# A change to a kernel

A Trainium2 kernel in raw Bass. Each change is traced through the code before it is run; then its result is given, and at the end why.

## The inputs

The reference program's inputs, by name, type and shape:

~~~text
x: float32 [8, 256, 256]
ctx_2048: float32 [8, 64, 256]
mask_Bx1xSxS2_ff0: float32 [8, 1, 256, 64]
mask_BxS2_ik0: int32 [8, 64]
L0_xattn_Wq: float32 [256, 256]
L0_xattn_bq: float32 [256]
L0_xattn_Wk: float32 [256, 64]
L0_xattn_bk: float32 [64]
L0_xattn_Wv: float32 [256, 64]
L0_xattn_bv: float32 [64]
L0_xattn_Wo: float32 [256, 256]
L0_xattn_bo: float32 [256]
L0_xattn_gamma: float32 [256]
L0_xattn_beta: float32 [256]
L1_xattn_q_w: float32 [256, 256]
L1_xattn_q_b: float32 [256]
L1_xattn_kv_w: float32 [256, 512]
L1_xattn_kv_b: float32 [512]
L1_xattn_out_w: float32 [256, 256]
L1_xattn_out_b: float32 [256]
L1_xattn_postnorm_w: float32 [256]
L1_xattn_mlp_w1: float32 [256, 1024]
L1_xattn_mlp_b1: float32 [1024]
L1_xattn_mlp_w2: float32 [1024, 256]
L1_xattn_mlp_b2: float32 [256]
L2_xattn_w_q: float32 [256, 256]
L2_xattn_w_k: float32 [256, 256]
L2_xattn_w_v: float32 [256, 256]
L2_xattn_w_o: float32 [256, 256]
L2_xattn_alpha: float32 []
L3_xattn_ln1_scale: float32 [256]
L3_xattn_ln1_offset: float32 [256]
L3_xattn_wq1: float32 [256, 2048]
L3_xattn_bq1: float32 [2048]
L3_xattn_wk1: float32 [256, 2048]
L3_xattn_bk1: float32 [2048]
L3_xattn_wv1: float32 [256, 2048]
L3_xattn_bv1: float32 [2048]
L3_xattn_wo1: float32 [2048, 256]
L3_xattn_bo1: float32 [256]
L3_xattn_bias_k1: float32 [1, 1, 16, 128]
L3_xattn_bias_v1: float32 [1, 1, 16, 128]
L3_xattn_ln2_scale: float32 [256]
L3_xattn_ln2_offset: float32 [256]
L3_xattn_wq2: float32 [256, 2048]
L3_xattn_bq2: float32 [2048]
L3_xattn_wk2: float32 [256, 2048]
L3_xattn_bk2: float32 [2048]
L3_xattn_wv2: float32 [256, 2048]
L3_xattn_bv2: float32 [2048]
L3_xattn_wo2: float32 [2048, 256]
L3_xattn_bo2: float32 [256]
L3_xattn_bias_k2: float32 [1, 1, 16, 128]
L3_xattn_bias_v2: float32 [1, 1, 16, 128]
L3_xattn_ln_mlp_scale: float32 [256]
L3_xattn_ln_mlp_offset: float32 [256]
L3_xattn_w_fc1: float32 [256, 1024]
L3_xattn_b_fc1: float32 [1024]
L3_xattn_w_fc2: float32 [1024, 256]
L3_xattn_b_fc2: float32 [256]
~~~

## The kernel

This version passes the check below. Parts that the changes do not touch are left out, as marked.

~~~python
from contextlib import ExitStack
import numpy as np
import concourse.bass as bass
from concourse import mybir
F32 = mybir.dt.float32
I32 = mybir.dt.int32
F32R = mybir.dt.float32r
BF16 = mybir.dt.bfloat16
ALU = mybir.AluOpType
ACT = mybir.ActivationFunctionType
X = mybir.AxisListType.X
PARTS = ((0, 0), (0, 1), (1, 0))
STACKED = ((0, 0), (0, 1), (1, 0), (1, 1), (0, 2), (2, 0))
STACK = len(STACKED)
STACK_DMAS = 2 * STACK
MASK_ROW = STACK * 16
MAX_ROW = MASK_ROW + 1
STACK_ROWS = MAX_ROW + 2
P = 128
D = 256
KT = D // P
B = 8
S = 256
SC = 64
QT_B = S // P
NQ = B * QT_B
T = B * S
# ... lines 28 to 32 left out
H1, D1 = 16, 16
QUADS, PIECES, UNITS = H1 // 4, 5, 2 * H1
KEYS1 = S + SC
# ... lines 36 to 38 left out
F = 1024
FT = F // P
CH = 512
NCH = T // CH
QC = CH // P
# ... lines 44 to 63 left out
class Steps:
    def __init__(self, sem, name, steps):
        self.sem, self.steps, self.per, self.k = sem(name), list(steps), len(steps), 0
        assert len(set(self.steps)) == self.per, name
    def now(self, i, step):
        return (i + 1) * self.per + (self.steps.index(step) + 1)
    def prev(self, i, step):
        return i * self.per + (self.steps.index(step) + 1)
    def end(self, iterations):
        return (iterations + 1) * self.per
    def did(self, step):
        assert self.steps[self.k % self.per] == step, (step, self.steps[self.k % self.per])
        self.k += 1
        return 1
class Tally:
    def __init__(self, sem, name, per, owned):
        self.sem, self.per, self.seed = sem(name), per, per + 1
        owned.append(self)
    def at(self, i, k=0):
        return i * self.per + (k + 1 + self.seed)
    def end(self, iterations):
        return self.at(iterations, -1)
class LaterTally(Tally):
    def __init__(self, earlier, iterations, per):
        self.sem, self.per, self.seed = earlier.sem, per, earlier.end(iterations)
# ... lines 89 to 93 left out
def build(nc, io, out):
    ctx = ExitStack()
    with ctx:
        def sem(name):
            return ctx.enter_context(nc.semaphore(name))
        def sb(name, shape, dt=F32, where=ctx):
            return where.enter_context(nc.sbuf_tensor(name, shape, dt))
# ... lines 101 to 124 left out
        early = ExitStack()
# ... lines 126 to 130 left out
        mask1 = sb("mask1", [P, B * SC], where=attn01)
# ... lines 132 to 148 left out
        y0 = sb("y0", [P, D], where=l0)
        st0 = sb("st0", [P, 6], where=l0)
        mv0 = [sb(f"mv0_{t}", [P, 4], where=l0) for t in range(2)]
        xn0 = [sb(f"xn0_{t}", [P, D], where=l0) for t in range(2)]
        xg0 = sb("xg0", [P, D], where=l0)
        l0.close()
        l1 = ExitStack()
        stack = lambda name, t, keys: sb(f"{name}1_{t}", [STACK_ROWS, H1, keys], BF16, where=l1)
        qs1, ks1 = ([stack(name, t, keys) for t in (1, 2)] for name, keys in (("qs", S), ("ks", KEYS1)))
        pT1 = [[sb(f"pT1_{t}_{r}", [P, 2 * S], where=l1) for r in range(PIECES)] for t in range(2)]
        vt1 = [sb(f"vt1_{t}", [P, 3, H1, 2 * D1], where=l1) for t in range(2)]
        oT1 = sb("oT1", [P, QUADS, S], where=l1)
        ao1 = sb("ao1", [P, QT_B, D], where=l1)
# ... lines 162 to 172 stand in the diff
        l1p = ExitStack()
        tc1 = sb("tc1", [P, KT, C], where=l1p)
        pc1 = sb("pc1", [P, 3, KT, C], BF16, where=l1p)
        l1p.close()
        mp1 = sb("mp1", [QT_B * H1, 2, P], BF16, where=l1)
        y1 = sb("y1", [P, QT_B, D], where=l1)
# ... lines 179 to 195 left out
        m1 = mlp_tiles(1, xT[:, 0, :].rearrange("p (k f) -> p k f", k=KT), xT[:, 1, :].rearrange("p (f d) -> p f d", f=FT), mlp1)
# ... lines 197 to 257 left out
        ppe = Steps(sem, "prep_pe", ["k0", "v0", "v1"])
        pdv = Steps(sem, "prep_dve", ["ones", "k0", "v0", "m1", "v1"])
# ... lines 260 to 265 left out
        E0 = tallies("l0_pe", own_pe, q=1, scores=4, turned_a=4, turned_b=4, values=4, heads=4, heads_turned=2, projected=2, normed_turned=2)
        A0 = tallies("l0_act", own_act, q_high=1, heads_out=4, weights=4, high=4, heads_turned=2, normed_turned=2)
        D0t = tallies("l0_dve", own_dve, q_low=1, masked=4, maxima=4, inverse=2, heads=2, sums=2, stats=2,
                      mean=2, eps=2, normed=2)
        G0s = tallies("l0_pool", own_pool, k_high=1, k_low=1, shifted=4, root=2, scaled=2, rows=2, bias=2)
        E1 = tallies("l1_pe", own_pe, k_ctx=1, q=1, k=1, v=1, scores=UNITS, max_turned=1, pieces=QUADS * PIECES, heads=QUADS,
                     heads_back=2, heads_turned=1, projected=1, normed_turned=1)
        A1 = tallies("l1_act", own_act, q=1, k=1, q_high=1, k_high=1, v=1, max_high=1, weights=QUADS * PIECES, heads=QUADS,
                     heads_turned=1, normed_turned=1, k_ctx=1, k_ctx_high=1)
        D1t = tallies("l1_dve", own_dve, maxima=UNITS, max_low=1, inverse=2, heads=2, sums=1, squares=2,
                      mean=1, normed=1)
        G1 = tallies("l1_pool", own_pool, k_ctx_rest=1, k_ctx_mid=1, k_ctx_low=1, rows=2, values_zero=2, values_ones=2, q_rest=1, k_rest=1, q_mid=1, k_mid=1, q_low=1, k_low=1, values=1,
                     mask=1, bias=1, root=1)
        dma_part = [sem(f"stored_parts_{t}") for t in range(2)]
# ... lines 280 to 286 stand in the diff
        EM = [mlp_counts(E1, B, up=("scores", FT), down=("heads", QC), turned=("heads_back", QC))]
        AM = [mlp_counts(A1, B, gelu=("weights", FT), h_high=("heads", FT), xc=("heads_turned", QC), wa_high=("q_high", 4))]
        DM = [mlp_counts(D1t, B, h_low=("maxima", FT), wa_low=("inverse", 4), wb_high=("squares", 4), x_high=("sums", 1),
                         stats=("heads", QC), mean=("mean", QC), eps=("normed", QC), normed=("max_low", QC))]
        DM[0].update(mlp_counts(G1, B, first=("k_ctx_rest", QC), rows=("k_ctx_mid", QC)))
        GM = [mlp_counts(G1, B, x_low=("q_low", 1), wb_low=("k_low", 4), root=("root", QC), xb=("bias", QC))]
        for of, steps in ((EM, dict(up=FT, down=QC, turned=QC)), (AM, dict(gelu=FT, h_high=FT, xc=QC, wa_high=4)),
                          (DM, dict(h_low=FT, wa_low=4, wb_high=4, x_high=1, stats=QC, mean=QC, eps=QC, normed=QC, first=QC, rows=QC)),
                          (GM, dict(x_low=1, wb_low=4, root=QC, xb=QC))):
# ... lines 296 to 330 left out
        def settle(eng):
            eng.nop(nofuse=True)
# ... lines 333 to 348 left out
        SLOT = ("U U k h K U U V U U Q U q U P U P U N U P U n P U P U B0 U P U B1 b0 U P P U V b1 U P U P P U P U T U t P U P P "
                "U U J h h U P U V j U U W w P U U P r m V M P P h").split()
        assert [SLOT.count(x) for x in "UPVh"] == [UNITS, QUADS * PIECES, QUADS, QUADS]
        OF_BATCH = dict(U=1, P=0, Q=3, K=3, W=1, T=-1, J=-1, N=-2, M=1, q=3, k=3, w=1, t=-1, j=-1, n=-2, m=1, r=-1,
# ... lines 353 to 362 stand in the diff
                        out.append((step, quad // QUADS, quad % QUADS))
                elif in_range(n + OF_BATCH[step]) and not (step in "QKqk" and n + OF_BATCH[step] < EARLY):
                    out.append((step, n + OF_BATCH[step], k))
            return out
# ... lines 367 to 379 left out
        def _(sp):
# ... lines 381 to 384 left out
            sp.dma_start(xT[:, :, 0:S], io["xT"][:, :, 0:S]).then_inc(dma_xT0, 16)
            sp.dma_start(w1[:, :], io["w1"]).then_inc(dma_w1, 16)
            sp.dma_start(xT[:, :, S:T], io["xT"][:, :, S:T]).then_inc(dma_xT, 16)
            sp.dma_start(xr[:, :, :], x_rows).then_inc(dma_x, 16)
            sp.dma_start(alpha[:, :], io["alpha"].partition_broadcast(P)).then_inc(dma_rowv, 16)
            sp.dma_start(row1[:, :, :], io["rows"][0:len(ROWS) - 3, :].partition_broadcast(P)).then_inc(dma_rowv, 16)
            sp.dma_start(row3[:, :, :], io["rows"][len(ROWS) - 3:, :].partition_broadcast(P)).then_inc(dma_rowv, 16)
            def wait(t, i, k=0):
                sp.wait_ge(t.sem, t.at(i, k))
# ... lines 394 to 402 stand in the diff
                    sp.dma_start(d[i, :, :, 0:S].rearrange("c p n -> p c n"),
                                 pt1[kind][i % 2][:, :, :, :].rearrange("p c k n -> p (c k) n")).then_inc(dma_part[i % 2], 16)
            def store_ctx1():
                wait(G1["k_ctx_low"], 0)
                for n in range(3 * KT):
                    sp.dma_start(k_parts[:, n, :, S:KEYS1].rearrange("b p n -> p b n"),
                                 pc1[:, n // KT, n % KT, :].rearrange("p (b n) -> p b n", b=B)
                                 ).then_inc(dma_part_ctx, 16)
            def load1(i):
                if i >= 3:
                    wait(E1["pieces"], i - 3, -1 + QUADS * PIECES)
# ... lines 414 to 416 left out
                for n, (a, b) in enumerate(STACKED):
                    rows = slice(n * D1, (n + 1) * D1)
                    for o, d, c in ((qs1, q_parts, a), (ks1, k_parts, b)):
                        sp.dma_start(o[i % 3][rows, :, :].rearrange("d h n -> d (h n)"),
                                     d[i, KT * c:KT * (c + 1), :, :].rearrange("k (d h) n -> (k d) (h n)", h=H1)).then_inc(dma_stack[i % 3], 16)
            def load_maxima1(i):
                wait(A1["max_high"], i)
# ... lines 424 to 429 left out
            wait(G1["rows"], 0, 1)
# ... lines 431 to 480 left out
        def _(pe):
# ... lines 482 to 502 left out
            def wait(t, i, k=0):
                pe.wait_ge(t.sem, t.at(i, k))
# ... lines 505 to 554 left out
                last.then_inc(E0["heads"].sem, 1)
            def normed_turned0(i, c):
                wait(D0t["normed"], i, c)
                if c == 0 and i + 2 < B:
                    wait(D0t["q_low"], i + 2)
                for kt in range(KT):
                    last = tr(ps[:, 7, kt * P:(kt + 1) * P], xn0[c][:, kt * P:(kt + 1) * P], ident)
                last.then_inc(E0["normed_turned"].sem, 1)
            def heads_turned0(i, c):
                wait(D0t["heads"], i, c)
                wait(A0["normed_turned"], i, c - 1)
                if i == c == 0:
                    wait(D0t["q_low"], 1)
                for kt in range(KT):
                    last = tr(ps[:, 7, kt * P:(kt + 1) * P], ao0[:, kt * P:(kt + 1) * P], ident)
                last.then_inc(E0["heads_turned"].sem, 1)
            def projected0(i, c):
                wait(A0["heads_turned"], i, c)
                for kt in range(KT):
                    last = mm(ps[:, 7, 0:D], aoT0[:, kt, :], wt(w0, W0, "wo")[:, kt, :], start=kt == 0, stop=kt == KT - 1)
                last.then_inc(E0["projected"].sem, 1)
            def project1(i, name, bank):
                for half in range(2):
                    for kt in range(KT):
                        x = xT[:, kt, i * S:(i + 1) * S]
                        lhs, rhs = ((x[:, half * P:(half + 1) * P], wt(w1, W1, "wv")[:, kt, :]) if name == "v" else
                                    (wt(w1, W1, "w" + name)[:, kt, half * P:(half + 1) * P], x))
                        last = mm(ps[:, bank, half * S:(half + 1) * S], lhs, rhs, start=kt == 0, stop=kt == KT - 1)
                last.then_inc(E1[name].sem, 1)
            def early1(i):
# ... lines 585 to 600 stand in the diff
                        wait(D0t["q_low"], 0)
                        pe.wait_ge(dma_xT, 16)
                    elif i:
                        wait(D0t["sums"], i - 2, 0)
# ... lines 605 to 609 left out
                elif step == "T":
                    if i == k == 0:
                        wait(A1["k_ctx"], 0)
                        pe.wait_ge(pdv.sem, pdv.now(0, "v0"))
                    turn0(i, k)
                elif step == "V":
# ... lines 616 to 635 stand in the diff
                    pe.wait_ge(pdv.sem, pdv.now(0, "v1"))
                h, t = u // 2, u % 2
                mm(ps[:, u % 2, 0:KEYS1], qs1[i % 3][0:MASK_ROW + 1, h, t * P:(t + 1) * P], ks1[i % 3][0:MASK_ROW + 1, h, :],
                   start=True, stop=True).then_inc(E1["scores"].sem, 1)
            def piece1(i, p):
                g, r = p // PIECES, p % PIECES
                if p == 0:
                    pe.wait_ge(dma_max, 64 * (i + 1))
                    if i == 0:
                        pe.wait_ge(pdv.sem, pdv.now(0, "v1"))
                wait(A1["weights"], i, p - 3)
# ... lines 647 to 656 left out
                last.then_inc(E1["pieces"].sem, 1)
            def values1(i, g):
                pT = pT1[(QUADS * i + g) % 2]
                wait(A1["heads"], i, g - 1)
                wait(A1["weights"], i, g * PIECES + 4)
                if g == 0:
                    wait(G1["values"], i)
                    wait(A1["v"], i)
# ... lines 665 to 669 left out
                last.then_inc(E1["heads"].sem, 1)
            def heads_back1(i, t):
                wait(A1["heads"], i, QUADS - 1)
                for g in range(QUADS):
                    last = tr(ps[:, 6 + t, g * P:(g + 1) * P], oT1[:, g, t * P:(t + 1) * P], ident)
                last.then_inc(E1["heads_back"].sem, 1)
            def turn_rows1(step, rows, bank):
# ... lines 677 to 679 left out
                last.then_inc(E1[step].sem, 1)
            def projected1(i):
                wait(A1["heads_turned"], i)
# ... lines 683 to 685 left out
                                  start=kt == 0, stop=kt == KT - 1)
                last.then_inc(E1["projected"].sem, 1)
            def maxima_turned1(i):
                wait(A1["v"], i)
# ... lines 690 to 697 stand in the diff
                        unit1(i, k)
                    elif move == "P":
                        piece1(i, k)
                    elif move == "V":
                        values1(i, k)
                    elif move == "Q":
                        if in_range(n):
                            wait(D1t["max_low"], n)
                        elif in_range(n + 2):
# ... lines 707 to 712 stand in the diff
                            wait(A1["k"], n + 2)
                        project1(i, "k", 6)
                    elif move == "N":
                        if in_range(n + 3):
                            wait(A1["q"], n + 3)
# ... lines 718 to 721 left out
                    elif move == "B0":
                        if in_range(n + 3):
                            wait(A1["k"], n + 3)
# ... lines 725 to 727 left out
                    elif move == "B1":
                        if in_range(n - 2):
                            wait(A1["normed_turned"], n - 2)
                        else:
                            wait(A1["q"], n + 3)
                        heads_back1(i, 1)
                    elif move == "T":
                        wait(D1t["heads"], i, 1)
                        turn_rows1("heads_turned", ao1, 6)
                    elif move == "W":
                        if in_range(n - 1):
                            wait(D1t["heads"], n - 1, 1)
# ... lines 740 to 746 left out
            def mlp_turn(i, t, bank=None):
                wait(DM[1]["normed"], i, t)
                wait(AM[1]["xc"], i, t - (2 if bank is None else 1))
                bank = 6 + t % 2 if bank is None else bank
                for kt in range(KT):
                    last = tr(ps[:, bank, kt * P:(kt + 1) * P], hnm[t % 2][:, kt * P:(kt + 1) * P], ident)
                last.then_inc(EM[1]["turned"].sem, 1)
# ... lines 754 to 768 left out
            def move2(move, k):
# ... lines 770 to 809 left out
                elif move == "T":
# ... lines 811 to 813 left out
                    tr(ps[0:SC, 0, 0:P], p2[k % 2][:, :], ident).then_inc(E2["weights_turned"].sem, 1)
                elif move == "O":
                    wait(A2["weights_turned"], k)
                    wait(D2["rows"], k - 1)
                    mm(ps[:, 1, 0:D], pT2[k % 2][:, :], v2[:, k // QT_B, :], start=True, stop=True).then_inc(E2["out"].sem, 1)
            def mlp_down(m, w, i, first):
                tiles = (first, first + 1)
                for t in tiles:
                    wait(DM[m]["rows"], i, t - QC)
# ... lines 823 to 837 left out
            def mlp_products(m, w):
                for i in range(NCH):
                    for f in range(FT):
                        mlp_up(m, w, i, f)
# ... lines 842 to 849 stand in the diff
            pe.wait_ge(D1t["normed"].sem, D1t["normed"].end(B))
            mlp_products(0, m1)
            for h in range(STEPS2):
                for move, k in step2(NCH, h):
# ... lines 854 to 921 left out
                def wait(t, i, k):
                    pe.wait_ge(t.sem, t.at(i, k + a * B * t.per))
# ... lines 924 to 930 left out
                    last.then_inc(E3["normed"].sem, 1)
# ... lines 932 to 1002 left out
                    pe.wait_ge(D3t["rows"].sem, attn_end(D3t["rows"], 0))
# ... lines 1004 to 1014 left out
        def _(act):
# ... lines 1016 to 1021 left out
            def wait(t, i, k=0):
                act.wait_ge(t.sem, t.at(i, k))
# ... lines 1024 to 1040 left out
            def own1(i, kind, bank):
                wait(E1[kind], i)
                if i:
                    wait(G1[f"{kind}_low"], i - 1)
                for mt in range(KT):
                    last = copy(t1[kind][:, mt, :], ps[:, bank, mt * S:(mt + 1) * S], bias=pvec(f"L1_b{kind}", mt))
                last.then_inc(A1[kind].sem, 1)
                wait(A1[kind], i)
                if i >= 2:
                    act.wait_ge(dma_part[i % 2], 32 * (i // 2))
                copy(pt1[kind][i % 2][:, 0, :, :], t1[kind][:, :, :]).then_inc(A1[f"{kind}_high"].sem, 1)
# ... lines 1052 to 1054 left out
            def turned0(i, u):
                wait(E0["values"], i, u - 2)
                for half, name in ((0, "a"), (1, "b")):
                    wait(E0[f"turned_{name}"], i, u)
                    last = copy(pT0[u % 2][:, 4 * half:4 * half + 4, :], ps[:, 4 + half, :].rearrange("p (k n) -> p k n", k=4))
                last.then_inc(A0["high"].sem, 1)
            def heads_out0(i, u):
                wait(E0["values"], i, u)
                wait(E0["heads"], i, u - 2)
                copy(oT0[u % 2][:, :], ps[:, 5, 0:2 * P]).then_inc(A0["heads_out"].sem, 1)
            def normed_columns0(i, c):
                wait(E0["normed_turned"], i, c)
# ... lines 1067 to 1069 left out
                last.then_inc(A0["normed_turned"].sem, 1)
            def heads_columns0(i, c):
                wait(E0["heads_turned"], i, c)
                wait(E0["projected"], i, c - 1)
                for kt in range(KT):
                    last = copy(aoT0[:, kt, :], ps[:, 7, kt * P:(kt + 1) * P], bias=pvec("L0_bv", kt))
                last.then_inc(A0["heads_turned"].sem, 1)
            for step, i, k in steps0("Q1 O0 C1 N-2 H-1 O1 E2 C2 E3 O2 N-1 C3 H0 E4 O3 E5 C4"):
# ... lines 1078 to 1080 left out
                        keys_ctx1()
                elif step == "C":
                    turned0(i, k)
                elif step == "E":
# ... lines 1085 to 1097 stand in the diff
                wait(E1["pieces"], i, p)
                if quad >= 2:
                    wait(E1["heads"], i, g - 2)
                exp(pT1[quad % 2][r][:, :], ps[:, 2 + (QUADS * PIECES * i + p) % 3, :], scale=SCALE1).then_inc(A1["weights"].sem, 1)
            def heads1(i, g):
                wait(E1["heads"], i, g)
                if i and g == 0:
                    wait(E1["heads_back"], i - 1, 1)
                copy(oT1[:, g, :], ps[:, 5, 0:S]).then_inc(A1["heads"].sem, 1)
            def columns1(step, i, bank, o, **scaled):
                wait(E1[step], i)
                for kt in range(KT):
                    last = copy(o(kt), ps[:, bank, kt * S:(kt + 1) * S], **{name: pvec(v, kt) for name, v in scaled.items()})
                last.then_inc(A1[step].sem, 1)
            def values1(i):
                wait(E1["v"], i)
                if i >= 2:
                    wait(E1["heads"], i - 2, QUADS - 1)
                if i == 0:
                    wait(G1["values_ones"], 0, 1)
                copy(vt1[i % 2][:, 0:2, :, 0:D1], ps[:, 7, :].rearrange("p (t h d) -> p t h d", t=QT_B, h=H1)
                     ).then_inc(A1["v"].sem, 1)
            def maxima_high1(i):
                wait(E1["max_turned"], i)
# ... lines 1122 to 1129 stand in the diff
                        weights1(i, k)
                    elif move == "h":
                        heads1(i, k)
                    elif move == "q":
                        own1(i, "q", 7)
                    elif move == "k":
                        own1(i, "k", 6)
                    elif move == "n":
                        columns1("normed_turned", i, 7, lambda kt: nT[:, kt, i * S:(i + 1) * S], scale="L1_norm")
                    elif move == "t":
                        if i:
# ... lines 1141 to 1146 stand in the diff
            def mlp_columns(i, t, bank=None):
                wait(EM[1]["turned"], i, t)
                wait(GM[1]["x_low"], i - 1)
                for kt in range(KT):
                    last = copy(xc3[:, kt, t * P:(t + 1) * P], ps[:, 6 + t % 2 if bank is None else bank, kt * P:(kt + 1) * P],
                                pvec("lnm_o", kt), pvec("lnm_s", kt))
                last.then_inc(AM[1]["xc"].sem, 1)
            def move2(move, k):
# ... lines 1155 to 1165 left out
                elif move == "w":
                    wait(E2["values_out"], 0, k)
                    copy(v2[:, 4 * k:4 * k + 4, :].rearrange("p b n -> p (b n)"), ps[0:SC, 6:8, :].rearrange("p k n -> p (k n)"),
                         scale=alpha[0:SC, :]).then_inc(A2["values_out"].sem, 1)
# ... lines 1170 to 1180 left out
                elif move == "c":
                    wait(E2["weights_turned"], k)
                    wait(E2["out"], k - 2)
                    copy(pT2[k % 2][:, :], ps[0:SC, 0, 0:P]).then_inc(A2["weights_turned"].sem, 1)
# ... lines 1185 to 1187 left out
            def mlp_gelu(m, w, loaded, func):
# ... lines 1189 to 1192 left out
                for i in range(NCH):
                    for f in range(FT):
                        wait(EM[m]["up"], i, f)
                        wait(DM[m]["h_low"], i, f - 2)
                        nc.scalar.activation(w["hf"][f % 2][:, :], ps[:, f % 2, :], func, bias=fvec(m, f)
                                             ).then_inc(AM[m]["gelu"].sem, 1)
# ... lines 1199 to 1206 stand in the diff
            act.wait_ge(E1["normed_turned"].sem, E1["normed_turned"].end(B))
            act.wait_ge(D1t["normed"].sem, D1t["normed"].end(B))
            mlp_gelu(0, m1, dma_m1, ACT.Gelu_apprx_tanh)
            for h in range(STEPS2):
                for move, k in step2(NCH, h):
# ... lines 1212 to 1257 left out
                def wait(t, i, k):
                    act.wait_ge(t.sem, t.at(i, k + a * B * t.per))
# ... lines 1260 to 1265 left out
                    last.then_inc(A3["normed"].sem, 1)
# ... lines 1267 to 1309 left out
                    act.wait_ge(D3t["rows"].sem, attn_end(D3t["rows"], 0))
# ... lines 1311 to 1318 left out
        def _(dve):
# ... lines 1320 to 1341 left out
                    last = v.tensor_scalar(vbd[:, :, hf, D0:D0 + 1], ones[:, 0:B * G0].unsqueeze(2), const("half", hf), None, ALU.mult)
                last.then_inc(pdv.sem, pdv.did("v0"))
            def mask_row0():
                v.tensor_scalar(mask1[:, :], maski[:, :], 0.0, MASKED, ALU.is_equal, ALU.mult).then_inc(pdv.sem, pdv.did("m1"))
            def values_ctx1():
                dve.wait_ge(ppe.sem, ppe.now(0, "v1"))
                for e in range(2):
                    heads = vc1[:, :, :, :].rearrange("p b (g e r) d -> p (b g) e r d", e=2, r=2)[:, :, e]
                    v.tensor_scalar(heads[:, :, :, D1:D1 + 1],
                                    const("half", e).unsqueeze(2).unsqueeze(3).broadcast_to([P, B * H1 // 4, 2, 1]),
                                    1.0, None, ALU.mult)
                    last = v.tensor_scalar(heads[:, :, :, 0:D1],
                                           ps[:, 0:4, :].rearrange("p k (g e r d) -> p (k g) e r d", e=2, r=2, d=D1)[:, :, e],
                                           const("half", e), None, ALU.mult)
                last.then_inc(pdv.sem, pdv.did("v1"))
            def wait(t, i, k=0):
                dve.wait_ge(t.sem, t.at(i, k))
            def own(t, i, k, ins):
                ins.then_inc(t.sem, 1)
                dve.wait_ge(t.sem, t.at(i, k))
            def queries0(i):
                wait(A0["q_high"], i)
# ... lines 1364 to 1366 left out
                last.then_inc(D0t["q_low"].sem, 1)
            def maxima0(i, u):
                t, hf = u // 2, u % 2
                wait(E0["scores"], i, u)
                wait(E0["turned_b"], i, u - 4)
# ... lines 1372 to 1375 left out
                v.tensor_reduce(mx0[u][:, :], p, X, ALU.max).then_inc(D0t["maxima"].sem, 1)
            def sums0(i, c):
                wait(E0["projected"], i, c)
                wait(G0s["bias"], i, c)
                own(D0t["sums"], i, c, v.tensor_tensor(y0[:, :], ps[:, 7, 0:D], xb0[c][:, :], ALU.add))
                own(D0t["stats"], i, c, v.bn_stats(st0[:, :], y0[:, :]))
                settle(dve)
                own(D0t["mean"], i, c, v.bn_aggr(mv0[c][:, 0:2], st0[:, :]))
                v.tensor_scalar(mv0[c][:, 2:3], mv0[c][:, 1:2], EPS0, None, ALU.add).then_inc(D0t["eps"].sem, 1)
            def normed0(i, c):
# ... lines 1386 to 1393 stand in the diff
                own(D0t["inverse"], i, c, v.reciprocal(ri0[:, :].unsqueeze(2), av[:, :, D0:D0 + 1]))
                wait(E0["heads_turned"], i, c - 1)
                for kt in range(KT):
                    last = v.tensor_tensor(
# ... lines 1398 to 1401 left out
                last.then_inc(D0t["heads"].sem, 1)
# ... lines 1403 to 1418 left out
            def maxima1(i, u):
                h, t = u // 2, u % 2
                wait(E1["scores"], i, u)
                if u == 0 and i >= 2:
                    wait(E1["max_turned"], i - 2)
                v.tensor_reduce(nm1[i % 2][:, t, h:h + 1], ps[:, u % 2, 0:KEYS1], X, ALU.max, negate=True
                                ).then_inc(D1t["maxima"].sem, 1)
            def heads_out1(i, t):
                wait(E1["heads_back"], i, t)
                av = ps[:, 6 + t, :].rearrange("p (h d) -> p h d", h=H1)
                own(D1t["inverse"], i, t, v.reciprocal(ri1[:, t, :].unsqueeze(2), av[:, :, D1:D1 + 1]))
                if i:
                    wait(E1["heads_turned"], i - 1)
                v.tensor_tensor(ao1[:, t, :].rearrange("p (h d) -> p h d", h=H1), av[:, :, 0:D1],
                                ri1[:, t, :].unsqueeze(2).broadcast_to([P, H1, D1]), ALU.mult).then_inc(D1t["heads"].sem, 1)
            def residual1(i):
                wait(E1["projected"], i)
                wait(G1["bias"], i)
# ... lines 1437 to 1441 left out
                v.tensor_scalar(ms1[:, 1, :], ms1[:, 0, :], 1.0 / D, EPS1, ALU.mult, ALU.add).then_inc(D1t["mean"].sem, 1)
            def normed1(i):
                wait(G1["root"], i)
                if i:
                    wait(E1["normed_turned"], i - 1)
                for t in range(QT_B):
                    last = v.tensor_scalar(n1[:, t, :], y1[:, t, :], ms1[:, 2, t:t + 1], None, ALU.mult)
                last.then_inc(D1t["normed"].sem, 1)
# ... lines 1450 to 1460 stand in the diff
                    elif move in ("b0", "b1"):
                        heads_out1(i, int(move == "b1"))
                    elif move == "j":
# ... lines 1464 to 1478 left out
                                ).then_inc(DM[1]["normed"].sem, 1)
            def mlp_input_high(m, w, i):
                if m:
                    wait(AM[1]["xc"], i, QC - 1)
# ... lines 1483 to 1500 left out
                    v.scalar_tensor_tensor(xr[:, k, :], ps[:, 1, 0:D], sm[:, 2:3], xr[:, k, :], ALU.mult, ALU.add).then_inc(D2["rows"].sem, 1)
# ... lines 1502 to 1534 left out
                        v.tensor_tensor(rows, ps[:, 2 + t, D:2 * D], rows, ALU.add).then_inc(DM[m]["rows"].sem, 1)
# ... lines 1536 to 1600 left out
            def attend(a):
                def wait(t, i, k):
                    dve.wait_ge(t.sem, t.at(i, k + a * B * t.per))
# ... lines 1604 to 1620 left out
                                    ).then_inc(D3t["normed"].sem, 1)
# ... lines 1622 to 1643 left out
                    v.tensor_tensor(rows(i, k), ps[:, 7, 0:D], xb3[k % 2][:, :], ALU.add).then_inc(D3t["rows"].sem, 1)
# ... lines 1645 to 1665 left out
                def early():
# ... lines 1667 to 1695 left out
        def _(pool):
# ... lines 1697 to 1707 left out
            def wait(t, i, k=0):
                pool.wait_ge(t.sem, t.at(i, k))
            def alone1(t, i, k, ins):
                ins.then_inc(t.sem, 1)
                wait(t, i, k)
                settle(pool)
# ... lines 1714 to 1719 left out
            def keys0(i):
# ... lines 1721 to 1724 left out
                wait(G0s["k_high"], i)
                settle(pool)
                g.tensor_tensor(kp0[1][:, :, :], k, kp0[0][:, :, :].bitcast(F32), ALU.subtract).then_inc(G0s["k_low"].sem, 1)
            def shift0(i, u):
                wait(D0t["maxima"], i, u)
                p = p0[u][:, :].rearrange("p (h k) -> p h k", k=SC)
                g.tensor_tensor(p, p, mx0[u][:, :].unsqueeze(2).broadcast_to([P, H0 // 2, SC]), ALU.subtract).then_inc(G0s["shifted"].sem, 1)
            def keys_ctx1():
                wait(A1["k_ctx_high"], 0)
                g.tensor_tensor(tc1[:, :, :], tc1[:, :, :], pc1[:, 0, :, :], ALU.subtract).then_inc(G1["k_ctx_rest"].sem, 1)
                wait(G1["k_ctx_rest"], 0)
                settle(pool)
                g.tensor_copy(pc1[:, 1, :, :], tc1[:, :, :]).then_inc(G1["k_ctx_mid"].sem, 1)
                wait(G1["k_ctx_mid"], 0)
                settle(pool)
                g.tensor_tensor(pc1[:, 2, :, :], tc1[:, :, :], pc1[:, 1, :, :], ALU.subtract).then_inc(G1["k_ctx_low"].sem, 1)
            def rows0(i, c):
                wait(D0t["normed"], i, c)
                wait(G0s["rows"], i, c - 1)
                g.tensor_tensor(xg0[:, :], xn0[c][:, :], prow("L0_gamma"), ALU.mult).then_inc(G0s["scaled"].sem, 1)
                wait(G0s["scaled"], i, c)
                settle(pool)
                g.tensor_tensor(xq(i, c), xg0[:, :], prow("L0_beta"), ALU.add).then_inc(G0s["rows"].sem, 1)
            def bias0(i, c):
                wait(D0t["sums"], i, c - 2)
                settle(pool)
                g.tensor_tensor(xb0[c][:, :], xq(i, c), prow("L0_bo"), ALU.add).then_inc(G0s["bias"].sem, 1)
# ... lines 1752 to 1757 stand in the diff
                    keys0(i)
                    if i == 0:
                        keys_ctx1()
                elif step == "M":
# ... lines 1762 to 1769 left out
                elif step == "R":
                    root0(i, k)
                    for early, at in ((0, B - 2), (1, B - 1)):
                        if i == at and k == 1:
                            settle(pool)
# ... lines 1775 to 1780 stand in the diff
                    bias0(i, k)
            def values1(i):
                if i >= 2:
                    wait(E1["heads"], i - 2, QUADS - 1)
# ... lines 1785 to 1798 stand in the diff
                g.tensor_tensor(xb1[:, :, :], xr[:, QT_B * i:QT_B * (i + 1), :], prow("L1_bo").unsqueeze(1).broadcast_to([P, QT_B, D]),
                                ALU.add).then_inc(G1["bias"].sem, 1)
            def root1(i):
                wait(D1t["mean"], i)
                g.tensor_tensor(ms1[:, 2, :], ms1[:, 1, :], const("minus_half").broadcast_to([P, QT_B]), ALU.pow
# ... lines 1804 to 1811 stand in the diff
                alone1(G1["values_zero"], 0, t, g.memset(vt1[t][:, :, :, :], 0.0))
                alone1(G1["values_ones"], 0, t, g.memset(vt1[t][:, 0:2, :, D1:D1 + 1], 1.0))
            for n in SLOTS:
                if in_range(n - 1):
# ... lines 1816 to 1828 left out
            def mlp_input_low(m, w, i):
# ... lines 1830 to 1832 left out
                g.tensor_tensor(low[:, :, :], x, high[:, :, :].bitcast(F32), ALU.subtract).then_inc(GM[m]["x_low"].sem, 1)
# ... lines 1834 to 1852 left out
            pool.wait_ge(E1["normed_turned"].sem, E1["normed_turned"].end(B))
            pool.wait_ge(D1t["normed"].sem, D1t["normed"].end(B))
            pool.wait_ge(A1["normed_turned"].sem, A1["normed_turned"].end(B))
# ... lines 1856 to 1862 left out
                def wait(t, i, k):
                    pool.wait_ge(t.sem, t.at(i, k + a * B * t.per))
# ... lines 1865 to 1910 left out
                    pool.wait_ge(DM[0]["rows"].sem, DM[0]["rows"].end(NCH))
# ... lines 1912 to 1915 left out
                    pool.wait_ge(D3t["rows"].sem, attn_end(D3t["rows"], 0))
# ... lines 1917 to 1923 left out
            pool.wait_ge(D3t["rows"].sem, attn_end(D3t["rows"], 1))
            mlp_low(1, m3, "b_fc2")
def kernel(**inputs):
# ... lines 1927 to 1936 left out
    rows = np.arange(P)
    const = np.concatenate([
        np.eye(P, dtype=f), (rows[:, None] // D0 % 4 == np.arange(4)).astype(f) * f(SCALE0),
# ... lines 1940 to 1952 left out
    def heads(n):
# ... lines 1954 to 1990 left out
~~~

## The check

Each version is built for the chip and then run in the instruction-level simulator with its race detector on. The run must end, and the outputs must be finite and agree with the reference within bounds. A version can fail by a data race, a semaphore race, a deadlock, NaN or inf, wrong values, a read of memory that it has not written, or a refusal by the build. The simulator fills memory that was never written with NaN and refuses most reads of bytes that still belong to an earlier tile. The race detector takes semaphore waits and drains, with what follows from them, as order. Queue order serves between TensorE's matmuls and transposes, except in the row-tile case below; on another engine it does not order a compute instruction's write after an earlier compute instruction's read, whatever the distance. It also counts as data races, when nothing orders them, two engines on one PSUM bank and 32-partition quadrant, reads included; two matmuls from different row tiles of one tiling mode into one bank and quadrant; and two Pool instructions in which different Q7 cores both read or both write the same 16 partitions, the cores being counted from each operand's start partition. A wait on an engine's compute instruction covers its earlier compute instructions. Most reads of SBUF or PSUM bytes last written under another tensor's name are refused, padding included.

## Change 1, to the kernel above

~~~diff
--- before.py
+++ after.py
@@ -162,11 +162,11 @@
         aoT1 = sb("aoT1", [P, KT, S], where=l1)
         xb1 = sb("xb1", [P, QT_B, D], where=l1)
         sq1 = sb("sq1", [P, D], where=l1)
-        nm1 = [sb(f"nm1_{t}", [P, QT_B, H1], where=l1) for t in range(2)]
         ri1 = sb("ri1", [P, QT_B, H1], where=l1)
         ms1 = sb("ms1", [P, 3, QT_B], where=l1)
-        sb("beside_l0", [P, 32], where=l1)
+        sb("beside_l0", [P, 96], where=l1)
         qs1, ks1 = [stack("qs", 0, S)] + qs1, [stack("ks", 0, KEYS1)] + ks1
+        nm1 = [sb(f"nm1_{t}", [P, QT_B, H1], where=l1) for t in range(2)]
         t1 = {n: sb(f"{n}1", [P, KT, S], where=l1) for n in "qk"}
         pt1 = {n: [sb(f"{n}p1_{t}", [P, 3, KT, S], BF16, where=l1) for t in range(2)] for n in "qk"}
         oz1 = sb("oz1", [3 * H1, KEYS1], BF16, where=l1)
@@ -280,7 +280,6 @@
         dma_part_ctx = sem("stored_parts_ctx")
         dma_stack = [sem(f"loaded_stacks_{t}") for t in range(3)]
         dma_max = sem("loaded_maxima")
-        dma_rows = sem("loaded_rows")
         def mlp_counts(earlier, iterations, **names):
             return {k: LaterTally(earlier[name], 1 if name.startswith("k_ctx") else iterations, per)
                     for k, (name, per) in names.items()}
@@ -353,10 +352,13 @@
                         B0=-1, B1=-1, b0=-1, b1=-1)
         EARLY = 2
         SLOTS = range(EARLY - 3, B + 2)
+        SLOT_FIRST = ("U U U U U U U U K U U U U U U k U Q U U U U U U q U W U U U U U w U U U U U M m").split()
+        assert SLOT_FIRST.count("U") == UNITS
         def slot(n):
             out = []
-            for at, step in enumerate(SLOT):
-                k = SLOT[:at].count(step)
+            order = SLOT_FIRST if n == SLOTS[0] else SLOT
+            for at, step in enumerate(order):
+                k = order[:at].count(step)
                 if step in "Vh":
                     quad = QUADS * n + k - 1
                     if 0 <= quad < QUADS * B:
@@ -394,9 +396,9 @@
                 settle(sp)
             def rows1(tiles):
                 for t in tiles:
-                    sp.dma_start(qs1[t][MASK_ROW:MASK_ROW + 1, :, :], oz1[0:H1, 0:S]).then_inc(dma_rows, 16)
-                    sp.dma_start(ks1[t][MASK_ROW:MASK_ROW + 1, :, 0:S], oz1[2 * H1:3 * H1, 0:S]).then_inc(dma_rows, 16)
-                    sp.dma_start(ks1[t][MAX_ROW:MAX_ROW + 2, :, :], oz1[0:2 * H1, :]).then_inc(dma_rows, 16)
+                    sp.dma_start(qs1[t][MASK_ROW:MASK_ROW + 1, :, :], oz1[0:H1, 0:S]).then_inc(dma_stack[t], 16)
+                    sp.dma_start(ks1[t][MASK_ROW:MASK_ROW + 1, :, 0:S], oz1[2 * H1:3 * H1, 0:S]).then_inc(dma_stack[t], 16)
+                    sp.dma_start(ks1[t][MAX_ROW:MAX_ROW + 2, :, :], oz1[0:2 * H1, :]).then_inc(dma_stack[t], 16)
             def store1(i):
                 for kind, d in (("q", q_parts), ("k", k_parts)):
                     wait(G1[f"{kind}_low"], i)
@@ -585,16 +587,17 @@
                 wait(D0t["masked"], B - 1, 2 + i)
                 project1(i, "q", 2 * i)
                 project1(i, "k", 2 * i + 1)
-            def values_ctx1():
-                wait(A1["q"], EARLY - 1)
-                wait(A1["k"], EARLY - 1)
-                for b in range(B):
+            def values_ctx1(half):
+                wait(A1["q"], half)
+                wait(A1["k"], half)
+                for b in range(half * B // 2, (half + 1) * B // 2):
                     for hf in range(2):
                         for kt in range(KT):
                             last = mm(ps[HALF * hf:HALF * (hf + 1), b // 2, (b % 2) * D:(b % 2 + 1) * D],
                                       cT[:, kt, b * SC:(b + 1) * SC], wt(w1, W1, "wv")[:, kt, :],
                                       start=kt == 0, stop=kt == KT - 1)
-                last.then_inc(ppe.sem, ppe.did("v1"))
+                if half:
+                    last.then_inc(ppe.sem, ppe.did("v1"))
             for step, i, k in steps0("T1 N-2 S4 V1 H-1 S5 P-1 B0 B1 T2 S6 V2 N-1 T3 H0 S7 V3 P0 T4 Q2 B2 V4 B3"):
                 if step == "Q":
                     if i == 1:
@@ -616,20 +619,21 @@
                     values0(i, k)
                     if i == B - 1 and 1 <= k < 1 + EARLY:
                         early1(k - 1)
-                    elif i == B - 1 and k == 1 + EARLY:
-                        values_ctx1()
                 elif step == "B":
                     heads0(i, k)
+                    if i == B - 1 and k == 3:
+                        values_ctx1(0)
                 elif step == "H":
                     heads_turned0(i, k)
                 elif step == "P":
                     projected0(i, k)
+                    if i == B - 1 and k == 1:
+                        values_ctx1(1)
                 elif step == "N":
                     normed_turned0(i, k)
             def unit1(i, u):
                 if u == 0:
-                    pe.wait_ge(dma_stack[i % 3], STACK_DMAS * 16 * (i // 3 + 1))
-                    pe.wait_ge(dma_rows, 9 * 16)
+                    pe.wait_ge(dma_stack[i % 3], 3 * 16 + STACK_DMAS * 16 * (i // 3 + 1))
                     wait(G1["mask"], i)
                 wait(D1t["maxima"], i, u - 2)
                 if i == 0 and u < 2:
@@ -690,8 +694,6 @@
                 wait(D1t["maxima"], i, UNITS - 1)
                 tr(ps[0:QT_B * H1, 7, 0:P], nm1[i % 2][:, :, :].rearrange("p t h -> p (t h)"), ident
                    ).then_inc(E1["max_turned"].sem, 1)
-            for t in (A0["normed_turned"], D0t["normed"], D0t["heads"]):
-                pe.wait_ge(t.sem, t.end(B))
             for n in SLOTS:
                 for move, i, k in slot(n):
                     if move == "U":
@@ -707,6 +709,9 @@
                             wait(A1["q"], n + 2)
                         project1(i, "q", 7)
                     elif move == "K":
+                        if n == SLOTS[0]:
+                            for t in (A0["normed_turned"], D0t["normed"], D0t["heads"]):
+                                pe.wait_ge(t.sem, t.end(B))
                         if in_range(n - 2):
                             wait(D1t["sums"], n - 2)
                         elif in_range(n + 2):
@@ -842,8 +847,8 @@
                         if m and i == 0 and f == 1:
                             pe.wait_ge(D3t["rows"].sem, attn_end(D3t["rows"], 1))
                             pe.wait_ge(A3["copied_b"].sem, attn_end(A3["copied_b"], 1))
-                        if m and i + 1 < NCH and 2 <= f < 2 + QC:
-                            mlp_turn(i + 1, f - 2)
+                        if m and i + 1 < NCH and FT - QC <= f:
+                            mlp_turn(i + 1, f - (FT - QC))
                     for t in range(0, QC, 2):
                         mlp_down(m, w, i, t)
             pe.wait_ge(A1["normed_turned"].sem, A1["normed_turned"].end(B))
@@ -1085,13 +1090,16 @@
                     weights0(i, k)
                 elif step == "O":
                     heads_out0(i, k)
-                    if i == B - 1 and 1 <= k < 1 + EARLY:
-                        own1(k - 1, "q", 2 * k - 2)
-                        own1(k - 1, "k", 2 * k - 1)
+                    if i == B - 1 and k == 1:
+                        own1(0, "q", 0)
+                        own1(0, "k", 1)
                 elif step == "N":
                     normed_columns0(i, k)
                 elif step == "H":
                     heads_columns0(i, k)
+                    if i == B - 1 and k == 1:
+                        own1(1, "q", 2)
+                        own1(1, "k", 3)
             def weights1(i, p):
                 g, r = p // PIECES, p % PIECES
                 quad = QUADS * i + g
@@ -1122,8 +1130,6 @@
                 if i:
                     act.wait_ge(dma_max, 64 * i)
                 copy(mp1[:, 0, :], ps[0:QT_B * H1, 7, 0:P]).then_inc(A1["max_high"].sem, 1)
-            for t in (D0t["normed"], G0s["rows"], E0["normed_turned"]):
-                act.wait_ge(t.sem, t.end(B))
             for n in SLOTS:
                 for move, i, k in slot(n):
                     if move == "P":
@@ -1141,6 +1147,9 @@
                             wait(E1["projected"], i - 1)
                         columns1("heads_turned", i, 6, lambda kt: aoT1[:, kt, :], bias="L1_bv")
                     elif move == "w":
+                        if n == SLOTS[0]:
+                            for t in (D0t["normed"], G0s["rows"], E0["normed_turned"]):
+                                act.wait_ge(t.sem, t.end(B))
                         values1(i)
                     elif move == "m":
                         maxima_high1(i)
@@ -1199,8 +1208,8 @@
                         wait(EM[m]["down"], i, -1)
                         wait(AM[m]["gelu"], i, f)
                         copy(w["h"][0][:, f, :], w["hf"][f % 2][:, :]).then_inc(AM[m]["h_high"].sem, 1)
-                        if m and i + 1 < NCH and 2 <= f < 2 + QC:
-                            mlp_columns(i + 1, f - 2)
+                        if m and i + 1 < NCH and FT - QC <= f:
+                            mlp_columns(i + 1, f - (FT - QC))
                     for h in range(0 if m else STEPS2):
                         for move, k in step2(i, h):
                             move2(move, k)
@@ -1386,8 +1395,8 @@
                 wait(G0s["root"], i, c)
                 wait(E0["normed_turned"], i, c - 2)
                 wait(G0s["scaled"], i, c - 2)
-                v.tensor_scalar(xn0[c][:, :], y0[:, :], mv0[c][:, 0:1], mv0[c][:, 3:4], ALU.subtract, ALU.mult
-                                ).then_inc(D0t["normed"].sem, 1)
+                v.scalar_tensor_tensor(xn0[c][:, :], y0[:, :], mv0[c][:, 0:1], mv0[c][:, 3:4].broadcast_to([P, D]), ALU.subtract, ALU.mult
+                                       ).then_inc(D0t["normed"].sem, 1)
             def heads0(i, c):
                 wait(E0["heads"], i, 2 * c + 1)
                 av = ps[:, 6, :].rearrange("p (h d) -> p h d", d=2 * D0)
@@ -1450,11 +1459,12 @@
             def maxima_low1(i):
                 wait(A1["max_high"], i)
                 v.tensor_tensor(mp1[:, 1, :], ps[0:QT_B * H1, 7, 0:P], mp1[:, 0, :], ALU.subtract).then_inc(D1t["max_low"].sem, 1)
-            for t in (A0["normed_turned"], G0s["rows"], E0["normed_turned"]):
-                dve.wait_ge(t.sem, t.end(B))
             values_ctx1()
             dve.wait_ge(dma_rowv, 48)
             for n in SLOTS:
+                if n == SLOTS[1]:
+                    for t in (A0["normed_turned"], G0s["rows"], E0["normed_turned"]):
+                        dve.wait_ge(t.sem, t.end(B))
                 for move, i, k in slot(n):
                     if move == "U":
                         maxima1(i, k)
@@ -1752,6 +1762,14 @@
             def root0(i, c):
                 wait(D0t["eps"], i, c)
                 root(mv0[c][:, 3:4], mv0[c][:, 2:3]).then_inc(G0s["root"].sem, 1)
+            def mask_row1(i, *own_work):
+                if i >= 3:
+                    wait(E1["pieces"], i - 3, QUADS * PIECES - 1)
+                wait(*own_work)
+                settle(pool)
+                alone1(G1["mask"], i, 0, g.tensor_copy(
+                    ks1[i % 3][MASK_ROW:MASK_ROW + 1, :, S:KEYS1],
+                    mask1[MASK_ROW:MASK_ROW + 1, i * SC:(i + 1) * SC].unsqueeze(1).broadcast_to([1, H1, SC])))
             pool.wait_ge(pdv.sem, pdv.now(0, "k0"))
             for step, i, k in steps0("R-2 G-4 K1 M2 X0 G-3 M3 R-1 M4 M5 X1"):
                 if step == "K":
@@ -1775,6 +1793,9 @@
                             parts1(early, "q")
                             settle(pool)
                             parts1(early, "k")
+                            if early == 0:
+                                pool.wait_ge(pdv.sem, pdv.now(0, "m1"))
+                                mask_row1(0, G1["k_low"], 0)
                 elif step == "G":
                     rows0(i, k)
                 elif step == "X":
@@ -1785,14 +1806,6 @@
                 else:
                     pool.wait_ge(pdv.sem, pdv.now(0, "v1"))
                 g.tensor_copy(vt1[i % 2][:, 2, :, 0:D1 + 1], vc1[:, i, :, :]).then_inc(G1["values"].sem, 1)
-            def mask_row1(i, *own_work):
-                if i >= 3:
-                    wait(E1["pieces"], i - 3, QUADS * PIECES - 1)
-                wait(*own_work)
-                settle(pool)
-                alone1(G1["mask"], i, 0, g.tensor_copy(
-                    ks1[i % 3][MASK_ROW:MASK_ROW + 1, :, S:KEYS1],
-                    mask1[MASK_ROW:MASK_ROW + 1, i * SC:(i + 1) * SC].unsqueeze(1).broadcast_to([1, H1, SC])))
             def bias1(i):
                 if i:
                     wait(D1t["sums"], i - 1)
@@ -1804,8 +1817,6 @@
                                 ).then_inc(G1["root"].sem, 1)
             for t in (A0["normed_turned"], D0t["normed"], E0["normed_turned"], G0s["rows"]):
                 pool.wait_ge(t.sem, t.end(B))
-            pool.wait_ge(pdv.sem, pdv.now(0, "m1"))
-            mask_row1(0, G1["k_low"], EARLY - 1)
             for t in range(2):
                 wait(G1["k_low"], EARLY - 1)
                 settle(pool)
~~~

### Trace

1. The hunks, in order.
 - Allocation: the two `nm1` tiles move behind the third stack pair, and `beside_l0` grows from 32 to 96 fp32.
 - Semaphores: `dma_rows` is removed.
 - `slot`: a list `SLOT_FIRST` serves n = SLOTS[0].
 - `rows1`: its three DMAs per tile now add to `dma_stack[t]`.
 - PE `values_ctx1` is split in halves, banks 0-1 and 2-3, called after `heads0(7,3)` and `projected0(7,1)`.
 - `unit1` has a new threshold on `dma_stack`.
 - PE: the layer 0 end waits move into "K" of the first slot.
 - MLP 1: `mlp_turn` and `mlp_columns` go from f = 2..5 to f = 4..7.
 - ACT: `own1(1, ...)` moves from O2 to H(7,1), and the end waits move to "w".
 - DVE: `normed0` becomes `scalar_tensor_tensor`, and the end waits move to SLOTS[1].
 - Pool: `mask_row1(0)` moves into layer 0, after `parts1(0,"k")`.

2. Allocation. Each `nm1` is 2*16 fp32, so 64 fp32 for two. Ahead of `qs1[0]` stood 64 + 32 + 6 + 32 = 134 fp32. Now it is 32 + 6 + 96 = 134, so `qs1[0]` and `ks1[0]` keep their addresses. `nm1` lies behind them and later l1 tiles shift by 256 bytes. `ri1` and `ms1` move down 256 bytes, inside layer 0's old space. The total cannot be formed, but growth is 256 bytes per partition.

3. `SLOT_FIRST`. SLOTS[0] is -1. By `OF_BATCH`, U, W, w, M, m give batch 0, and Q, K, q, k give batch 2. P, T, N, J, B0 and the like are negative and drop out; V and h give quad = -4 + k - 1 < 0. The U count is 8+6+1+6+1+5+5 = 32, which the assert accepts. So no step of the old slot -1 is lost. Relative order is K, Q, W, M on PE and k, q, w, m on ACT, the order that the old list gives each.

4. Can `dma_stack[t]` be met by different increments? Tile 0 gets 3*16 = 48 from `rows1` and 12*16 = 192 from `load1(0)`; `unit1(0,0)` waits for 48 + 192 = 240, the full sum. The next increments come from `load1(3)`, which begins with `wait(E1["pieces"], i - 3, -1 + QUADS * PIECES)`, after that wait on PE. For i = 7, tile 1: 48 + 192*3 = 624, three loads (1, 4, 7). The old 9*16 says that each tile's rows were written once, so 48 is right. The Trainium skill's page on DMA warns that intermediate values of a shared semaphore prove nothing; here only full sums are waited for in the printed lines. The order in which SP calls `rows1` is left out. Closed by the 240.

5. Units before the end of layer 0. `unit1(0,u)` writes banks 0 and 1 and reads tile 0 only. Its earlier tenants: scores of batch 7, read under D0t masked, for which `early1` waited; q0 and k0, read by ACT, for which `values_ctx1(0)` waits at index 0; context values, read by DVE, closed by `pe.wait_ge(pdv.sem, pdv.now(0, "v1"))` for u = 0 and 1. Bank 6 and bank 7 are first touched at K and Q, behind the moved `t.end(B)` waits for A0 normed_turned, D0t normed and D0t heads. D0t normed follows the last `sums0` read of bank 7.

6. The split halves. Half 0 takes b = 0..3, `b // 2` = 0 and 1; half 1 takes 2 and 3. Half 1 waits for A1 q and k at index 1, whose copies read banks 2 and 3. Only half 1 calls `did("v1")`, once. Is there a cycle? PE issues H(7,1), then ACT does `heads_columns0(7,1)` and `own1(1, ...)`. PE's `projected0(7,1)` needs only the former and increments before half 1. `own1(1,"q")` needs E1 q at 1 (PE, V2) and G1 q_low at 0, from `parts1(0,"q")` after `root0(6,1)`. Pool's `parts1(0, ...)` needs `own1(0)` on ACT, still right after O1. `root0(7,1)` needs eps(7,1), hence projected(7,1), already issued. No cycle among printed lines.

7. `mask_row1(0)` on Pool. It reads `mask1` partition 96, written by DVE `mask_row0`, ordered by the wait for `m1`. It writes row 96, columns 256..319 of `ks1[0]`; the row DMA writes columns 0..255 of that row, and loads write rows 0..95, so no bytes coincide. `wait(*own_work)`, `settle` and `alone1` keep neighbouring Pool work apart, as the check asks where different Q7 cores both read or both write the same 16 partitions. Could `m1` come too late, since Pool now stops before `root0(7,0)` and `bias0(7,1)`? The call of `mask_row0` is left out; the `pdv` order only puts it after v0 and before v1. A call ahead of DVE's `normed0(7,0)` is safe. This remains open.

8. DVE in slot -1. It writes `nm1[0]`, beyond layer 0, and `mp1`, which lies over `tc1`. The write of `mp1` follows A1 max_high, hence the scores, hence the stacks loaded from `k_parts`, into which `pc1`, made from `tc1`, was stored. The wait on those stores inside `load1` is among left-out lines. `ri1`, inside layer 0's space, is first written by b0 at n = 1, after the waits at SLOTS[1] = 0. PE reads `nm1` after `wait(D1t["maxima"], i, UNITS - 1)`, all 32 columns written.

9. ACT in slot -1. `own1(2,"k",6)` and `own1(2,"q",7)` write `t1` and `pt1`, both behind `beside_l0`. They wait for G1 k_low/q_low at 1 and `dma_part[0]` >= 32. `vt1`, which lies in layer 0's space, is first written by Pool's memsets, behind Pool's unchanged end waits, and by `values1`, behind the moved ones.

10. `normed0`. (y0 - mean) * rstd with rstd as a [P, 256] stride-0 fp32 operand. Both tensors are in SBUF from partition 0, so the Vector page's different-quadrant hang does not arise. Column 3 is written by Pool and waited for by `wait(G0s["root"], i, c)`. Same value as before.

11. MLP 1. FT - QC = 4, so f = 4..7 gives t = 0..3 on PE and ACT alike, four per chunk. ACT's `gelu(i,7)` needs h_low(i,5), and xc(i+1,3) now follows h_high(i,7). A DVE wait for that xc placed before h_low(i,5) would close a ring. DVE's place for `mlp_input_high(i+1)` is left out. `hnm` reuse: turned(i+1,0) comes after up(4), which the printed gelu chain ties to h_low a few f earlier. Banks 6 and 7 are apart from the up banks 0-1 and the down banks 2-5.

12. Weighing. No printed line shows a fault. The riskiest new access is PE's writing banks 0 and 1 and DVE's writing `nm1` before layer 0 has ended; the v1 wait and the new address behind `ks1[0]` close these. The open points are unseen: where `mask_row0` is called, SP's order of rows and loads for tiles 1 and 2 against the end of layer 0, and DVE's MLP order. If one fails, a deadlock or a race would show. The forecast is a pass.

Verdict before the run: it passes the check (chance of passing: 71 in 100).

### Result

The version passed the check.

## Why change 1 passed

A near version failed with a data race:

~~~text
RaceCondition: Single-core race (core 0)
WRITE(xg0) without proper synchronization with prior op WRITE(qs1_0) that updates loaded_rows to 16, but this WRITE only waited on loaded_rows >= 0. The prior op is SDMA packets on HWDGE queue of SP (qSPDynamicHW) engines 0,1,2,3,4,5,6,7,8,9,10,11,12,13,14,15 (#17 on engine 0).
Prior Instruction I-73 :  SP DMACopy out=[dt.bfloat16@qs1_0_set+393216:[[4096, 1], [256, 16], [1, 256]]] in=[dt.bfloat16@oz1_set:[[320, 16], [1, 1], [1, 256]]] queue=qSPDynamicHW mode=Copy oob_is_err=True cce_op=AluOpType.bypass single_packet=False ant_dge_precooked=False  update:S[loaded_rows]+=16
[cut]
~~~

From that version to this one:

~~~diff
--- before.py
+++ after.py
@@ -165,5 +165,5 @@
         ri1 = sb("ri1", [P, QT_B, H1], where=l1)
         ms1 = sb("ms1", [P, 3, QT_B], where=l1)
-        sb("beside_l0", [P, 32], where=l1)
+        sb("beside_l0", [P, 96], where=l1)
         qs1, ks1 = [stack("qs", 0, S)] + qs1, [stack("ks", 0, KEYS1)] + ks1
         nm1 = [sb(f"nm1_{t}", [P, QT_B, H1], where=l1) for t in range(2)]
@@ -281,5 +281,4 @@
         dma_stack = [sem(f"loaded_stacks_{t}") for t in range(3)]
         dma_max = sem("loaded_maxima")
-        dma_rows = sem("loaded_rows")
         def mlp_counts(earlier, iterations, **names):
             return {k: LaterTally(earlier[name], 1 if name.startswith("k_ctx") else iterations, per)
@@ -398,7 +397,7 @@
             def rows1(tiles):
                 for t in tiles:
-                    sp.dma_start(qs1[t][MASK_ROW:MASK_ROW + 1, :, :], oz1[0:H1, 0:S]).then_inc(dma_rows, 16)
-                    sp.dma_start(ks1[t][MASK_ROW:MASK_ROW + 1, :, 0:S], oz1[2 * H1:3 * H1, 0:S]).then_inc(dma_rows, 16)
-                    sp.dma_start(ks1[t][MAX_ROW:MAX_ROW + 2, :, :], oz1[0:2 * H1, :]).then_inc(dma_rows, 16)
+                    sp.dma_start(qs1[t][MASK_ROW:MASK_ROW + 1, :, :], oz1[0:H1, 0:S]).then_inc(dma_stack[t], 16)
+                    sp.dma_start(ks1[t][MASK_ROW:MASK_ROW + 1, :, 0:S], oz1[2 * H1:3 * H1, 0:S]).then_inc(dma_stack[t], 16)
+                    sp.dma_start(ks1[t][MAX_ROW:MAX_ROW + 2, :, :], oz1[0:2 * H1, :]).then_inc(dma_stack[t], 16)
             def store1(i):
                 for kind, d in (("q", q_parts), ("k", k_parts)):
@@ -635,6 +634,5 @@
             def unit1(i, u):
                 if u == 0:
-                    pe.wait_ge(dma_stack[i % 3], STACK_DMAS * 16 * (i // 3 + 1))
-                    pe.wait_ge(dma_rows, (9 if i else 3) * 16)
+                    pe.wait_ge(dma_stack[i % 3], 3 * 16 + STACK_DMAS * 16 * (i // 3 + 1))
                     wait(G1["mask"], i)
                 wait(D1t["maxima"], i, u - 2)
~~~

The place most easily broken is the start of `qs1[0]`. SP's `rows1` writes row 96 of `qs1[0]`, from the tile's first byte on, while layer 0 still runs. So the tile has to start behind every layer 0 tile, the last printed of which is `xg0`. Before the change `nm1`, `ri1`, `ms1` and the spacer stood ahead of it after `sq1`: 64 + 32 + 6 + 32 = 134 fp32 per partition. Change 1 moves `nm1` behind the stacks, and `sb("beside_l0", [P, 96], where=l1)` puts its 64 fp32 back: 32 + 6 + 96 = 134.

The near version moved `nm1` but kept `[P, 32]`, which leaves 70. `qs1[0]` then starts 256 bytes earlier. Its message names the pair: the DMA write of `qs1_0` at row 96 (offset 393216 = 96 * 4096) and a later write of `xg0`, which is Pool's `rows0`, with no wait on that DMA. The checker's rule, from the message, is that a DMA's write from SP's queue and another engine's later write to the same bytes need a wait between them; here the bytes are kept apart instead. In the passing kernel before the change, `nm1` itself filled that gap.

The early units also write `nm1[0]` from DVE before layer 0 ends; behind `ks1[0]` it is clear of layer 0's tiles.

On a chip. No chip run of this version is shown, and a pass in the simulator leaves that open.

The trace in hindsight. The forecast was right. Step 2 decided it: 134 fp32 on both sides, recounted, so `qs1[0]` keeps its address; it did not say that SP's row write during layer 0 is why the address matters. The sums 32, 240 and 624 also hold. Steps 6, 7, 8, 9 and 11 rested in part on left-out lines: the `steps0` order, the call of `mask_row0`, the store waits in `load1`, the place of `vt1`, and DVE's MLP order. The pass settles, for the simulator, the open doubts on `m1` coming too late, on SP's rows and loads, and on a ring in the second MLP.

To carry over. When a tile is moved out from in front of a buffer that is written while an earlier, overlaid scope is still live, add up what still stands ahead of that buffer and check that its start stays past the earlier scope's last tile.
